# A change to a kernel

A Trainium2 kernel in Tile for eight cores. Each change is traced through the code before it is run; then its result is given, and at the end why.

## The inputs

From the reference program:

~~~python
kernel_name = 'mk_metaformer_d1_conv_nchw256_43d981'
~~~

The reference program's inputs, by name, type and shape, before any split over the cores:

~~~text
x: bfloat16 [4, 256, 64, 64]
L0_conv_w_off0: bfloat16 [27, 256, 3, 3]
L0_conv_b_off0: bfloat16 [27]
L0_conv_w0: bfloat16 [256, 256, 3, 3]
L0_conv_b0: bfloat16 [256]
L0_conv_w_off1: bfloat16 [27, 256, 3, 3]
L0_conv_b_off1: bfloat16 [27]
L0_conv_w1: bfloat16 [256, 256, 3, 3]
L0_conv_b1: bfloat16 [256]
L0_conv_w_off2: bfloat16 [27, 256, 3, 3]
L0_conv_b_off2: bfloat16 [27]
L0_conv_w2: bfloat16 [256, 256, 3, 3]
L0_conv_b2: bfloat16 [256]
L0_ffn_gate_w: bfloat16 [256, 8]
L0_ffn_gate_b: bfloat16 [8]
L0_ffn_W1: bfloat16 [8, 256, 512]
L0_ffn_b1: bfloat16 [8, 512]
L0_ffn_W2: bfloat16 [8, 512, 256]
L0_ffn_b2: bfloat16 [8, 256]
~~~

## The kernel

This version passes the check below. Parts that the changes do not touch are left out, as marked.

~~~python
import numpy as np
import ml_dtypes
import concourse.bass as bass
import concourse.tile as tile
from concourse import mybir
from concourse.kernels import custom_comms
from concourse.kernels.custom_comms.mesh import tile_mesh_allgather_device
BF = mybir.dt.bfloat16
F32 = mybir.dt.float32
I32 = mybir.dt.int32
ACT = mybir.ActivationFunctionType
ALU = mybir.AluOpType
AX = mybir.AxisListType
TOK = 2048
CH = 512
ST = 256
NS = 8
ORDER = (0, 7, 1, 6, 2, 5, 3, 4)
LA = 3
CAP = 64
LAG = 4
PAIRS = [[0, 1], [2, 3], [4, 5], [6, 7]]
def input_shard_spec():
    return {"x": (("core_a", "core_b"), None, None, None)}
def geom(layer):
    if layer == 0:
        rows, cols, halo, pitch = 12, 10, 4, 66
        ws, step = [8] + [4] * 13 + [6], 4
    else:
        rows, cols, halo, pitch = 6, 10, 2, 66
        ws, step = [10] + [8] * 7, 8
    blocks, x0 = [], -1
    for i, w in enumerate(ws):
        blocks.append((x0, w, i * step))
        x0 += w
    return rows, cols, halo, pitch, step, blocks
REACH = (3 * 63 / 64, 63 / 64, 63 / 64)
ROW_B, ROW_P, ROW_C, KROWS = 96, 97, 105, 106
P = 4 * 64 + 4
P2 = 2 * 64 + 4
F2 = 9 * P2
def constants():
    su = np.zeros((KROWS, 2, 3, 128), np.float32)
# ... lines 44 to 49 left out
    for k in range(9):
        g, a = divmod(k, 3)
        for r in range(32):
            col = 32 * a + r
            ch = 2 * k + 1 if r < 16 else 2 * k
            b27[ch, g * 128 + col] = 1
            for j in range(3):
                su[32 * j + ch, :, g, col] = 1
            for v in range(2):
                su[ROW_P + 4 * v + (a if r < 16 else 3), v, g, col] = 1
            if r < 16:
                su[ROW_C, :, g, col] = -r
                sm[ROW_C, g, col] = 40.0
            else:
                su[ROW_C, :, g, col] = (g - 1) - (r - 16)
                b27[18 + k, 384 + g * 96 + col] = 1
# ... lines 66 to 102 left out
def kernel(tc, ins, outs):
# ... lines 104 to 121 left out
    IW = 67
    GF = [nc.dram_tensor(f"image{i}", [IW * IW, 256], BF) for i in range(3)]
    LF = [nc.dram_tensor(f"rows{i}", [TOK, 256], BF) for i in range(3)]
    AF = [nc.dram_tensor(f"both{i}", [2 * TOK, 256], BF) for i in range(3)]
    HB = [geom(i)[2] * 64 for i in range(3)]
    PT = [geom(i)[3] for i in range(3)]
    HALO = [geom(i)[2] for i in range(3)]
    Lx = [nc.dram_tensor(f"lrow{i}", [(32 + 2 * HALO[i]) * PT[i], 256], BF) for i in range(3)]
    EE = [None] + [nc.dram_tensor(f"edge{i}", [6 * HB[i], 256], BF) for i in (1, 2)]
    SND = [None] + [nc.dram_tensor(f"send{i}", [2 * HB[i], 256], BF) for i in (1, 2)]
    Hd = [nc.dram_tensor(f"hat{j}", [32, 2 * F2], BF) for j in range(4)]
    cw_d = [nc.dram_tensor(f"cwd{c}", [16, CH], BF) for c in range(4)]
    from contextlib import ExitStack
    with tc.sbuf_pool(name="const", bufs=1) as cp, tc.sbuf_pool(name="keep", bufs=1) as kp, \
            tc.psum_pool(name="ps", bufs=1) as pp:
        def pst(shape, dt, tag, bufs):
            return pp.tile(shape, dt, name=tag, tag=tag, bufs=bufs)
# ... lines 139 to 141 left out
        call = cp.tile([128, cbuf.shape[1]], BF, name="call")
        nc.sync.dma_start(out=call[:], in_=c_all[:, :])
        x_c = kp.tile([128, 2, TOK], BF, name="x_c")
        xv = ins["x"].rearrange("b (cc p) h w -> p cc (b h w)", p=128)
        xh = kp.tile([128, 2, 256], BF, name="xh")
        nc.sync.dma_start(out=xh[:], in_=xv[:, :, bass.ds(32 * 64 - half * 256, 256)])
        nc.sync.dma_start(out=x_c[:, :, 0:CH], in_=xv[:, :, bass.ds(half * TOK, CH)])
        woraw0 = cp.tile([27, 2304], BF, name="woraw0")
# ... lines 150 to 152 left out
        side = cp.tile([128, 2], F32, name="side")
        nc.sync.dma_start(out=side[:], in_=c_side[bass.ds(half * 128, 128), :])
        def cst(n):
            a, b, r = coff[n]
            return call[0:r, a:b]
# ... lines 158 to 163 left out
        hi = vp.tile([KROWS, TOK], BF, name="hi")
        mhalf = cp.tile([128, 4], F32, name="mhalf")
        nc.vector.memset(mhalf[:], -0.5)
        zer = cp.tile([128, F2 // 2], BF, name="zer")
# ... lines 168 to 170 left out
        amax = cp.tile([114, 3, ST], BF, name="amax")
        nc.vector.memset(amax[96:114], 0.0)
        hrow = HALO[0] * PT[0]
        l0 = Lx[0][:, :]
        nc.gpsimd.dma_start(out=hi[96:106, :], in_=c_pos[:, :])
        nc.gpsimd.dma_start(out=bass.AP(l0.tensor, l0.offset + 64 * 256, [[66 * 256, 40], [1, 512]]), in_=zer[0:40, 0:512])
        for j in range(4):
            nc.gpsimd.dma_start(out=Hd[j][:, :].rearrange("r (q f) -> (r q) f", q=4), in_=zer[:])
        def late_zeros():
            for i in (1, 2):
                l1 = Lx[i][:, :]
                nc.gpsimd.dma_start(out=bass.AP(l1.tensor, l1.offset + 64 * 256, [[66 * 256, 36], [1, 512]]), in_=zer[0:36, 0:512])
                for b0 in (0, 5):
                    nc.gpsimd.dma_start(out=EE[i][b0 * HB[i]:(b0 + 1) * HB[i], :], in_=zer[:, 0:256])
        WT, WO, SU, SM, BB = {}, {}, {}, {}, {}
        OFFW = {}
        def fetch_off_weights(i):
            if i == 0 and not OFFW:
                woraw = woraw0
            else:
                woraw = vp.tile([27, 2304], BF, name="woraw", tag="woraw")
                nc.sync.dma_start(out=woraw[:], in_=ins[f"L0_conv_w_off{i}"].rearrange("o c a b -> o (c a b)"))
            bo = vp.tile([27, 1], BF, name="bo", tag="bo", bufs=2)
            nc.sync.dma_start(out=bo[:], in_=ins[f"L0_conv_b_off{i}"].rearrange("(o u) -> o u", u=1))
            bb = vp.tile([128, 2], F32, name="bb", tag="bb", bufs=2)
            nc.gpsimd.dma_start(out=bb[:], in_=ins[f"L0_conv_b{i}"].rearrange("(oc p) -> p oc", p=128))
            OFFW[i] = woraw, bo, bb
        def load_off_weights(i):
            woraw, bo, bb = OFFW[i]
            wo = vp.tile([128, 2, 9, 32], BF, name="wo", tag="wo", bufs=2)
            nc.vector.memset(wo[:], 0.0)
            wv = woraw[:].rearrange("o (c k) -> o k c", k=9)
            for cc in range(2):
                ps = pst([128, 9, 32], BF, "tp", 2)
                for k in range(9):
                    nc.tensor.transpose(ps[:, k, 0:27], wv[:, k, cc * 128:(cc + 1) * 128], ident[0:27, 0:27])
                nc.vector.tensor_copy(wo[:, cc, :, 0:27], ps[:, :, 0:27])
                yield
            v = 0 if i == 0 else 1
            su = vp.tile([KROWS, 3 * 128], BF, name="su", tag="su", bufs=2)
            sm = vp.tile([KROWS, 3 * 96], BF, name="sm", tag="sm", bufs=2)
            nc.vector.tensor_copy(su[:], cst("su")[:, v * 384:(v + 1) * 384])
            nc.vector.tensor_copy(sm[:], cst("sm"))
            for dst, a, n in ((su, 0, 384), (sm, 384, 288)):
                pb = pst([1, 384], F32, "tp", 2)
                nc.tensor.matmul(pb[:, 0:n], bo[:], cst("b27")[:, a:a + n], start=True, stop=True)
                nc.vector.tensor_copy(dst[96:97, :], pb[:, 0:n])
                yield
            WO[i], SU[i], SM[i], BB[i] = wo, su, sm, bb
        WRAW = {}
        def fetch_conv_weights(i):
            WRAW[i] = wp_.tile([128, 2, 2304], BF, name="wraw", tag="wraw")
            nc.sync.dma_start(out=WRAW[i][:], in_=ins[f"L0_conv_w{i}"].rearrange("(oc p) c a b -> p oc (c a b)", p=128))
        def load_conv_weights(i):
            wraw = WRAW[i]
            wt = wp_.tile([128, 2, 9, 256], BF, name="wt", tag="wt", bufs=2)
            WT[i] = wt
            for cc in range(2):
                for k0 in range(0, 9, 3):
                    ps = pst([128, 3, 256], BF, "tp", 2)
                    for k in range(3):
                        for oc in range(2):
                            wv = wraw[:, oc, :].rearrange("o (c k) -> o k c", k=9)
                            nc.tensor.transpose(ps[:, k, oc * 128:(oc + 1) * 128], wv[:, k0 + k, cc * 128:(cc + 1) * 128], ident)
                    if cc == 0:
                        nc.vector.tensor_copy(wt[:, cc, k0:k0 + 3, :], ps[:])
                    else:
                        nc.scalar.copy(wt[:, cc, k0:k0 + 3, :], ps[:])
                    yield
        def ln_tok(pool, src, ntile, eps, tokbuf, tag="tp", bufs=2):
            mv = pool.tile([128, ntile, 2], F32, name="ln_mv", tag="ln_mv", bufs=3)
            rs = pool.tile([128, ntile], F32, name="ln_rs", tag="ln_rs", bufs=3)
            nm = pool.tile([128, ntile], F32, name="ln_nm", tag="ln_nm", bufs=3)
            ps = pst([128, ntile, 256], BF, tag, bufs)
            for t in range(ntile):
                for cc in range(2):
                    nc.tensor.transpose(ps[:, t, cc * 128:(cc + 1) * 128], src(cc, t), ident)
            yield
            st = pool.tile([128, ntile, 6], F32, name="ln_st", tag="ln_st", bufs=2)
            for t in range(ntile):
                nc.vector.bn_stats(st[:, t, :], ps[:, t, :])
            for t in range(ntile):
                nc.vector.bn_aggr(mv[:, t, :], st[:, t, :])
            nc.vector.tensor_scalar(rs[:], mv[:, :, 1], eps, None, ALU.add)
            nc.gpsimd.tensor_tensor(rs[:], rs[:], mhalf[:, 0:ntile], ALU.pow)
            yield
            nc.vector.scalar_tensor_tensor(nm[:], mv[:, :, 0], -1.0, rs[:], ALU.mult, ALU.mult)
            for t in range(ntile):
                nc.scalar.activation(tokbuf[:, t, :], ps[:, t, :], ACT.Identity, bias=nm[:, t:t + 1], scale=rs[:, t:t + 1])
        FC = {}
        FC[0] = wp_.tile([128, 2, 34, 64], BF, name="fc", tag="fc", bufs=2)
        tokh = vp.tile([128, 2, 256], BF, name="tokh")
        def put_rows(i, row, n, tile_, eng):
            for t in range(n):
                dst = Lx[i][:, :]
                eng.dma_start(out=bass.AP(dst.tensor, dst.offset + (row + 2 * t) * PT[i] * 256, [[PT[i] * 256, 2], [256, 64], [1, 256]]), in_=tile_[:, t, :])
        tokT = vp.tile([128, 2, 256], BF, name="tokT")
        tokB = vp.tile([128, 2, 256], BF, name="tokB")
        def norm_halo():
            yield from ln_tok(vp, lambda cc, t: xh[:, cc, t * 128:(t + 1) * 128], 2, 1e-6, tokh, "s", 4)
            nc.vector.tensor_scalar(tokT[:], tokh[:], side[:, 0:1], None, ALU.mult)
            nc.vector.tensor_scalar(tokB[:], tokh[:], side[:, 1:2], None, ALU.mult)
            put_rows(0, 0, 2, tokT, nc.sync)
            put_rows(0, 36, 2, tokB, nc.sync)
        def norm_strip(s_):
            tok = vp.tile([128, 2, 256], BF, name="tok", tag="tok", bufs=4)
            yield from ln_tok(vp, lambda cc, t: x_c[:, cc, s_ * ST + t * 128:s_ * ST + (t + 1) * 128], 2, 1e-6, tok, "s", 4)
            put_rows(0, 4 + 4 * s_, 2, tok, nc.sync)
            yield
            ps = pst([128, 2, 256], BF, "tp", 2)
            for t in range(2):
                for cc in range(2):
                    nc.tensor.transpose(ps[:, cc, t * 128:(t + 1) * 128], tok[:, t, cc * 128:(cc + 1) * 128], ident)
            nc.vector.tensor_copy(FC[0][:, :, 1 + 4 * s_:5 + 4 * s_, :], ps[:].rearrange("p cc (y x) -> p cc y x", x=64))
        HAL = {}
        def fetch_edges(i):
            hb = HB[i]
            hal = vp.tile([128, 256], BF, name="hal", tag="hal")
            nc.sync.dma_start(out=hal[0:64, :], in_=EE[i][bass.ds(half * (2 * hb) + hb - 64, 64), :])
            nc.sync.dma_start(out=hal[64:128, :], in_=EE[i][bass.ds(half * (2 * hb) + 3 * hb, 64), :])
            dst = Lx[i][:, :]
            for row, src in ((0, half * (2 * hb)), (34, half * (2 * hb) + 3 * hb)):
                nc.sync.dma_start(out=bass.AP(dst.tensor, dst.offset + row * PT[i] * 256, [[PT[i] * 256, 2], [1, 64 * 256]]),
                                  in_=EE[i][bass.ds(src, hb), :].rearrange("(y x) c -> y (x c)", x=64))
            HAL[i] = hal
        def edges(i):
            ps = pst([128, 2, 256], BF, "tp", 2)
            if i == 0:
                top, bot = ps[:, :, 64:128], ps[:, :, 128:192]
                for cc in range(2):
                    nc.tensor.transpose(ps[:, cc, 0:128], tokT[:, 1, cc * 128:(cc + 1) * 128], ident)
                    nc.tensor.transpose(ps[:, cc, 128:256], tokB[:, 0, cc * 128:(cc + 1) * 128], ident)
            else:
                top, bot = ps[:, :, 0:64], ps[:, :, 64:128]
                for cc in range(2):
                    nc.tensor.transpose(ps[:, cc, 0:128], HAL[i][:, cc * 128:(cc + 1) * 128], ident)
            nc.vector.tensor_copy(FC[i][:, :, 0, :], top)
            nc.vector.tensor_copy(FC[i][:, :, 33, :], bot)
        SS, WN, SAMP = {}, {}, {}
        cnt = [0]
        EX = {}
        def stage_a(i, s_):
            rows, cols, halo, pitch, step, blocks = geom(i)
            nb, wp = len(blocks), rows * cols
            fc, wo = FC[i], WO[i]
            sl = slice(s_ * ST, (s_ + 1) * ST)
            pso = pst([128, ST], F32, "b", 1)
            for kx in (1, 0, 2):
                dx = kx - 1
                xa, xb = max(0, -dx), 64 - max(0, dx)
                for cc in range(2):
                    for ky in range(3):
                        pv = pso[32 * ky:32 * ky + 32, :].rearrange("p (y x) -> p y x", x=64)
                        nc.tensor.matmul(pv[:, :, xa:xb], wo[:, cc, 3 * ky + kx, :],
                                         fc[:, cc, 4 * s_ + ky:4 * s_ + ky + 4, xa + dx:xb + dx],
                                         start=(kx == 1 and cc == 0), stop=(kx == 2 and cc == 1), skip_group_check=True)
            nc.scalar.copy(hi[0:96, sl], pso[0:96, :])
            yield
            yield
            H = vp.tile([96, 3, ST], BF, name="H", tag="H", bufs=3)
            a = vp.tile([114, 3, ST], BF, name="ha", tag="ha", bufs=2)
            m = vp.tile([96, 3, ST], BF, name="hm", tag="hm", bufs=2)
            hs_ = hi[:, sl]
            pu = pst([128, 2, ST], F32, "b", 1)
            for g in range(2):
                nc.tensor.matmul(pu[0:96, g, :], SU[i][:, g * 128:g * 128 + 96], hs_, start=True, stop=True)
            nc.scalar.activation(a[0:96, 0:2, :], pu[0:96], ACT.Abs)
            yield
            p2 = pst([128, 2, ST], F32, "b", 1)
            nc.tensor.matmul(p2[0:114, 0, :], SU[i][:, 256:370], hs_, start=True, stop=True)
            nc.tensor.matmul(p2[0:96, 1, :], SM[i][:, 192:288], hs_, start=True, stop=True)
            nc.scalar.activation(a[0:114, 2, :], p2[0:114, 0, :], ACT.Abs)
            nc.scalar.activation(m[:, 2, :], p2[0:96, 1, :], ACT.Sigmoid)
            yield
            pm = pst([128, 2, ST], F32, "b", 1)
            for g in range(2):
                nc.tensor.matmul(pm[0:96, g, :], SM[i][:, g * 96:(g + 1) * 96], hs_, start=True, stop=True)
            nc.scalar.activation(m[:, 0:2, :], pm[0:96], ACT.Sigmoid)
            nc.vector.tensor_scalar(H[:], a[0:96], 1.0, 0.0, ALU.subtract, ALU.min)
            yield
            nc.vector.tensor_tensor(H[:], H[:], m[:], ALU.mult)
            hd = Hd[cnt[0] % 4][:, :]
            cnt[0] += 1
            F = 9 * P
            def hap(off, ap):
                return bass.AP(hd.tensor, hd.offset + off, ap)
            for g in range(3):
                if i == 0:
                    nc.sync.dma_start(out=hap(3 * g * P, [[P + 1, 3], [F, 32], [1, ST]]), in_=H[:, g, :])
                else:
                    for h in range(2):
                        nc.sync.dma_start(out=hap(h * F2 + 3 * g * P2, [[P2 + 1, 3], [2 * F2, 32], [1, 128]]), in_=H[:, g, h * 128:(h + 1) * 128])
            nc.vector.tensor_tensor(amax[96:114, i, :], amax[96:114, i, :], a[96:114, 2, :], ALU.max)
            yield
            if i == 0:
                Ex = vp.tile([128, F], BF, name="Ex", tag="Ex", bufs=3)
                nc.sync.dma_start(out=Ex[0:wp, :], in_=hap(0, [[0, rows], [F, cols], [1, F]]))
                S = vp.tile([128, F], BF, name="S", tag="S", bufs=4)
                nc.sync.dma_start(out=S[0:wp, :], in_=hap(16 * F, [[F, rows], [0, cols], [1, F]]))
            else:
                Ex = vp.tile([128, F2], BF, name="Ex", tag="Ex", bufs=3)
                S = vp.tile([128, F2], BF, name="S", tag="S", bufs=4)
                for h in range(2):
                    nc.sync.dma_start(out=Ex[64 * h:64 * h + wp, :], in_=hap(h * F2, [[0, rows], [2 * F2, cols], [1, F2]]))
                    nc.sync.dma_start(out=S[64 * h:64 * h + wp, :], in_=hap((32 + 5 * h) * F2, [[2 * F2, rows], [0, cols], [1, F2]]))
                    for t in (Ex, S):
                        nc.sync.dma_start(out=t[64 * h + wp:64 * h + 64, :], in_=hap(0, [[2 * F2, 64 - wp], [1, F2]]))
            SS[i, s_], EX[i, s_] = S, Ex
        def windows(i, s_):
            rows, cols, halo, pitch, step, blocks = geom(i)
            nb, wp = len(blocks), rows * cols
            w = vp.tile([128, nb, 256], BF, name="win", tag="win", bufs=3)
            src = Lx[i][:, :]
            base = src.offset + 4 * s_ * pitch * 256
            for h in range(1 if i == 0 else 2):
                for r in range(rows):
                    a = 64 * h + cols * r
                    eng = nc.gpsimd if h == 0 else nc.sync
                    eng.dma_start(out=w[a:a + cols, :, :],
                                        in_=bass.AP(src.tensor, base + (2 * h + r) * pitch * 256, [[256, cols], [256 * step, nb], [1, 256]]))
            WN[i, s_] = w
        def stage_m(i, s_):
            rows, cols = geom(i)[0:2]
            wp, S = rows * cols, SS[i, s_]
            n = P if i == 0 else P2
            if i > 0:
                wp = 128
            for q in range(3):
                qs = slice(3 * n * q, 3 * n * (q + 1))
                nc.vector.tensor_tensor(S[0:wp, qs], EX[i, s_][0:wp, qs], S[0:wp, qs], ALU.mult)
                yield
        def stage_s(i, s_):
            rows, cols, halo, pitch, step, blocks = geom(i)
            wp = rows * cols
            samp = vp.tile([128, 2, 9, 264], BF, name="samp", tag="samp", bufs=2)
            SAMP[i, s_] = samp
            w, S = WN[i, s_], SS[i, s_]
            groups = []
            for bi, b in enumerate(blocks):
                if not groups or sum(x[1] for _, x in groups[-1]) + b[1] > 14:
                    groups.append([])
                groups[-1].append((bi, b))
            Sv = S[0:wp].rearrange("p (k t) -> p k t", k=9)
            for gr in groups:
                xs, nt = gr[0][1][0], sum(x[1] for _, x in gr)
                for cc in range(2):
                    ps = pst([128, CH], F32, "s", 4)
                    pv = ps[:, 0:36 * nt].rearrange("p (k y x) -> p k y x", y=4, x=nt)
                    for bi, (x0, nx, wx0) in gr:
                        rhs = Sv[:, :, x0 + 1:x0 + 2]
                        rhs = bass.AP(rhs.tensor, rhs.offset, [list(rhs.ap[0]), [P, 9], [64, 4], [1, nx]])
                        nc.tensor.matmul(pv[:, :, :, x0 - xs:x0 - xs + nx], w[0:wp, bi, cc * 128:(cc + 1) * 128], rhs, start=True, stop=True)
                    dst = samp[:, cc, :, :].rearrange("p k (y x) -> p k y x", x=66)[:, :, :, xs + 1:xs + 1 + nt]
                    if cc == 0:
                        nc.scalar.copy(dst, pv)
                    else:
                        nc.vector.tensor_copy(dst, pv)
                    yield
        def stage_s2(i, s_):
            rows, cols, halo, pitch, step, blocks = geom(i)
            wp = rows * cols
            samp = vp.tile([128, 2, 9, 264], BF, name="samp", tag="samp", bufs=2)
            SAMP[i, s_] = samp
            w, S = WN[i, s_], SS[i, s_]
            for lo, hi_ in ((0, 3), (3, 6), (6, 8)):
                xs, nt = blocks[lo][0], sum(b[1] for b in blocks[lo:hi_])
                pv = [[pst([128, CH], F32, "s", 4)[:, 0:18 * nt].rearrange("p (k y x) -> p k y x", y=2, x=nt) for h in range(2)] for cc in range(2)]
                for cc in range(2):
                    for bi in range(lo, hi_):
                        x0, nx, wx0 = blocks[bi]
                        for h in range(2):
                            rhs = S[64 * h:64 * h + wp, x0 + 1:x0 + 2]
                            rhs = bass.AP(rhs.tensor, rhs.offset, [list(rhs.ap[0]), [P2, 9], [64, 2], [1, nx]])
                            nc.tensor.matmul(pv[cc][h][:, :, :, x0 - xs:x0 - xs + nx], w[64 * h:64 * h + wp, bi, cc * 128:(cc + 1) * 128], rhs, start=True, stop=True)
                for cc in range(2):
                    for h in range(2):
                        dst = samp[:, cc, :, :].rearrange("p k (y x) -> p k y x", x=66)[:, :, 2 * h:2 * h + 2, xs + 1:xs + 1 + nt]
                        if h == 0:
                            nc.scalar.copy(dst, pv[cc][h])
                        else:
                            nc.vector.tensor_copy(dst, pv[cc][h])
                        yield
        def stage_c(i, s_):
            samp, wt, bb = SAMP[i, s_], WT[i], BB[i]
            sl = slice(s_ * ST, (s_ + 1) * ST)
            if i < 2 and s_ == ORDER[0]:
                FC[i + 1] = wp_.tile([128, 2, 34, 64], BF, name="fc", tag="fc", bufs=2)
            ps = pst([128, 2, ST], F32, "c", 1)
            for oc in range(2):
                n = 0
                for k in range(9):
                    for cc in range(2):
                        nc.tensor.matmul(ps[:, oc, :], wt[:, cc, k, oc * 128:(oc + 1) * 128], samp[:, cc, k, :].rearrange("p (y x) -> p y x", x=66)[:, :, k % 3:k % 3 + 64], start=(n == 0), stop=(n == 17))
                        n += 1
                        yield
            for oc in range(2):
                if i < 2:
                    nc.scalar.activation(FC[i + 1][:, oc, 1 + 4 * s_:5 + 4 * s_, :], ps[:, oc, :].rearrange("p (y x) -> p y x", x=64), ACT.Relu, bias=bb[:, oc:oc + 1])
                else:
                    rl = vp.tile([128, ST], BF, name="rl", tag="rl", bufs=2)
                    nc.scalar.activation(rl[:], ps[:, oc, :], ACT.Relu, bias=bb[:, oc:oc + 1])
                    nc.gpsimd.tensor_tensor(x_c[:, oc, sl], rl[:], x_c[:, oc, sl], ALU.add)
        def stage_t(i, s_):
            if i == 2:
                return
            tok = vp.tile([128, 2, 256], BF, name="tok", tag="tok", bufs=4)
            ps = pst([128, 2, 256], BF, "tp", 2)
            for t in range(2):
                y = 1 + 4 * s_ + 2 * t
                for cc in range(2):
                    nc.tensor.transpose(ps[:, t, cc * 128:(cc + 1) * 128], FC[i + 1][:, cc, y:y + 2, :].rearrange("p y x -> p (y x)"), ident)
            nc.vector.tensor_copy(tok[:], ps[:])
            if s_ == 0:
                nc.gpsimd.dma_start(out=SND[i + 1][0:128, :], in_=tok[:, 0, :])
            if s_ == 7:
                nc.gpsimd.dma_start(out=SND[i + 1][128:256, :], in_=tok[:, 1, :])
                custom_comms.collective(tc, "AllGather", ALU.bypass, PAIRS, ins=[SND[i + 1][:, :]],
                                        outs=[EE[i + 1][HB[i + 1]:5 * HB[i + 1], :]])
            put_rows(i + 1, 2 + 4 * s_, 2, tok, nc.gpsimd)
        def pull(gen, k):
            for _ in range(k):
                next(gen, None)
        def drain(gen):
            for _ in gen:
                pass
        gw = gp.tile([128, 2, 8], BF, name="gw")
        gb = gp.tile([1, 8], BF, name="gb")
        ones1 = gp.tile([1, 128], BF, name="ones1")
        b1 = gp.tile([128, 8, 4], F32, name="b1")
        b1r = gp.tile([32, 128], BF, name="b1r")
        b2 = gp.tile([8, 256], BF, name="b2")
        def fetch_gate():
            nc.sync.dma_start(out=gw[:], in_=ins["L0_ffn_gate_w"].rearrange("(dc p) e -> p dc e", p=128))
            nc.sync.dma_start(out=gb[:], in_=ins["L0_ffn_gate_b"].rearrange("(u e) -> u e", u=1))
            nc.sync.dma_start(out=b1r[:], in_=ins["L0_ffn_b1"].rearrange("e (hc p) -> (e hc) p", p=128))
            nc.sync.dma_start(out=b2[:], in_=ins["L0_ffn_b2"][:, :])
        def gate_consts():
            nc.vector.memset(ones1[:], 1.0)
            psb = pst([128, 32], BF, "tp", 2)
            nc.tensor.transpose(psb[:], b1r[:], ident[0:32, 0:32])
            nc.vector.tensor_copy(b1[:].rearrange("p e h -> p (e h)"), psb[:])
        W1, W2 = {}, {}
        def put_expert(e, flat):
            W1[e] = flat[:, 0:1024].rearrange("p (dc h) -> p dc h", dc=2)
            W2[e] = flat[:, 1024:2048].rearrange("p (hc d) -> p hc d", hc=4)
            nc.sync.dma_start(out=W1[e], in_=ins["L0_ffn_W1"][e, :, :].rearrange("(dc p) h -> p dc h", p=128))
            nc.sync.dma_start(out=W2[e], in_=ins["L0_ffn_W2"][e, :, :].rearrange("(hc p) d -> p hc d", p=128))
        XN, CWT, CWB, FTOK, POS = {}, {}, {}, {}, {}
        omax = gp.tile([128, 4], F32, name="omax")
        def base(c, t):
            return (c if t < 2 else 7 - c) * ST + (t % 2) * 128
        def gate(c):
            tok = gp.tile([128, 4, 256], BF, name="ftok", tag="ftok", bufs=4)
            ln = ln_tok(gp, lambda cc, t: x_c[:, cc, base(c, t):base(c, t) + 128], 4, 1e-5, tok)
            pull(ln, 1)
            yield
            pull(ln, 1)
            yield
            yield
            yield
            drain(ln)
            yield
            yield
            xn = gp.tile([128, 2, CH], BF, name="xn", tag="xn", bufs=2)
            for q in range(2):
                ps = pst([128, 2, 256], BF, "tp", 2)
                for t in range(2):
                    for cc in range(2):
                        nc.tensor.transpose(ps[:, cc, t * 128:(t + 1) * 128], tok[:, 2 * q + t, cc * 128:(cc + 1) * 128], ident)
                nc.vector.tensor_copy(xn[:, :, q * 256:(q + 1) * 256], ps[:])
                yield
            psl = pst([128, 4, 8], F32, "tp", 2)
            for t in range(4):
                for cc in range(2):
                    nc.tensor.matmul(psl[:, t, :], xn[:, cc, t * 128:(t + 1) * 128], gw[:, cc, :], start=(cc == 0), stop=False)
                nc.tensor.matmul(psl[:, t, :], ones1[:], gb[:], start=False, stop=True)
            yield
            lg = gp.tile([128, 4, 8], F32, name="lg", tag="lg", bufs=2)
            nc.vector.tensor_copy(lg[:], psl[:])
            mx = gp.tile([128, 4], F32, name="mx", tag="mx", bufs=2)
            nc.vector.reduce_max(mx[:], lg[:], axis=AX.X)
            ex = gp.tile([128, 4, 8], F32, name="exl", tag="exl", bufs=2)
            nc.vector.tensor_tensor(ex[:], lg[:], mx[:].unsqueeze(2).to_broadcast((128, 4, 8)), ALU.subtract)
            yield
            sg = gp.tile([128, 4, 8], F32, name="sg", tag="sg", bufs=2)
            nc.scalar.activation(sg[:], ex[:], ACT.Sigmoid)
            yield
            nc.vector.tensor_scalar(ex[:], sg[:], -1.0, 1.0, ALU.mult, ALU.add)
            nc.vector.reciprocal(ex[:], ex[:])
            nc.vector.tensor_tensor(ex[:], sg[:], ex[:], ALU.mult)
            sm_ = gp.tile([128, 4], F32, name="sme", tag="sme", bufs=2)
            nc.vector.reduce_sum(sm_[:], ex[:], axis=AX.X)
            nc.vector.reciprocal(sm_[:], sm_[:])
            nc.vector.tensor_tensor(ex[:], ex[:], sm_[:].unsqueeze(2).to_broadcast((128, 4, 8)), ALU.mult)
            gt = gp.tile([128, 4, 8, 8], F32, name="gt", tag="gt", bufs=2)
            eq = gp.tile([128, 4, 8, 8], F32, name="eq", tag="eq", bufs=2)
            B4 = (128, 4, 8, 8)
            pf = ex[:].unsqueeze(2).to_broadcast(B4)
            pe = ex[:].unsqueeze(3).to_broadcast(B4)
            nc.vector.tensor_tensor(gt[:], pf, pe, ALU.is_gt)
            nc.vector.tensor_tensor(eq[:], pf, pe, ALU.is_equal)
            nc.vector.tensor_tensor(eq[:], eq[:], tri.rearrange("p (e f) -> p e f", f=8).unsqueeze(1).to_broadcast(B4), ALU.mult)
            nc.vector.tensor_add(gt[:], gt[:], eq[:])
            yield
            rk = gp.tile([128, 4, 8], F32, name="rk", tag="rk", bufs=2)
            nc.vector.reduce_sum(rk[:], gt[:], axis=AX.X)
            nc.vector.tensor_scalar(rk[:], rk[:], 1.5, None, ALU.is_lt)
            cwp = gp.tile([128, 4, 16], BF, name="cwp", tag="cwp", bufs=4)
            selb = gp.tile([128, 4, 8], BF, name="selb", tag="selb", bufs=2)
            nc.vector.tensor_tensor(cwp[:, :, 0:8], ex[:], rk[:], ALU.mult)
            nc.vector.tensor_copy(selb[:], rk[:])
            yield
            yield
            psp = pst([128, 4, 8], F32, "tp", 2)
            for t in range(4):
                nc.tensor.matmul(psp[:, t, :], cst("before"), selb[:, t, :], start=True, stop=True)
            pos1 = gp.tile([128, 4, 8], F32, name="pos1", tag="pos1", bufs=2)
            nc.vector.scalar_tensor_tensor(pos1[:], psp[:], 1.0, rk[:], ALU.add, ALU.mult)
            nc.vector.tensor_copy(cwp[:, :, 8:16], pos1[:])
            nc.vector.reduce_max(omax[:, c:c + 1], pos1[:].rearrange("p t e -> p (t e)"), axis=AX.X)
            yield
            yield
            cwT = gp.tile([16, CH], BF, name="cwT", tag="cwT", bufs=4)
            ps = pst([16, 512], BF, "tp", 2)
            for t in range(4):
                nc.tensor.transpose(ps[:, t * 128:(t + 1) * 128], cwp[:, t, :], ident)
            nc.vector.tensor_copy(cwT[:], ps[:])
            nc.sync.dma_start(out=cw_d[c][:, :], in_=cwT[:])
            FTOK[c], POS[c] = tok, cwp
            XN[c], CWT[c] = xn, cwT
        items = [(i, s_) for i in range(3) for s_ in ORDER]
        from itertools import chain
# ... lines 603 to 605 left out
        LNS = {s_: norm_strip(s_) for s_ in ORDER}
# ... lines 607 to 635 left out
        for _ in range(6):
# ... lines 637 to 645 left out
        def pause(k):
            for _ in range(k):
                yield
        def edges_gen(i):
            edges(i)
            yield
            yield
        extra = iter(())
        for n in range(len(items) + 1):
            q = n % 8
            i = n // 8
            sgen = (stage_s if n < 8 else stage_s2)(*items[n]) if n < len(items) else iter(())
            cgen = stage_c(*items[n - 1]) if n > 0 else iter(())
            agen = iter(())
            if n + LA < len(items):
# ... lines 661 to 663 left out
            if i < 2:
# ... lines 665 to 667 left out
                if q == 1:
                    extra = chain(extra, load_off_weights(i + 1), load_conv_weights(i + 1))
            mgen = stage_m(*items[n + 1]) if n + 1 < len(items) else iter(())
            for k, _ in enumerate(sgen):
                if k == 1 and n >= 2:
                    stage_t(*items[n - 2])
                pull(cgen, 4 if k else 0)
                pull(agen, 1)
                pull(extra, 1)
# ... lines 677 to 688 left out
            if n in (14, 15):
                if n == 14:
                    w01 = wp_.tile([128, 2, 2304], BF, name="wraw", tag="wraw")
                put_expert(n - 14, w01[:, n - 14, :])
            if n in (17, 18):
                if n == 17:
                    w23 = wp_.tile([128, 2, 9, 256], BF, name="wt", tag="wt", bufs=2)
                    w45 = wp_.tile([128, 2, 34, 64], BF, name="fc", tag="fc", bufs=2)
                    w67 = wp_.tile([128, 2, 2048], BF, name="w67")
# ... lines 698 to 706 left out
        far = kp.tile([114, 1], BF, name="far")
        fmax = kp.tile([114, 3], F32, name="fmax")
        onesq = kp.tile([114, 128], BF, name="onesq")
        fsum = kp.tile([128, 16], BF, name="fsum")
        fall = kp.tile([128, 8, 16], BF, name="fall")
        ftot = kp.tile([128, 2], F32, name="ftot")
        fint = kp.tile([128, 1], I32, name="fint")
        ovf = kp.tile([128, 1], BF, name="ovf")
        fmx = kp.tile([128, 1], F32, name="fmx")
        nc.vector.memset(fsum[:], 0.0)
        def flags():
# ... lines 718 to 732 left out
            nc.vector.tensor_scalar(ftot[:], ftot[:], 1.0, None, ALU.min)
            nc.vector.scalar_tensor_tensor(fint[:], ftot[:, 0:1], 2.0, ftot[:, 1:2], ALU.mult, ALU.add)
        def send(fp, ot, c, strips, t0, N):
            every = fp.tile([128, 8, 2 * N], BF, name="every", tag=f"every{N}", bufs=2)
            tile_mesh_allgather_device(tc, every[:], ot[:].rearrange("p d t -> p (d t)"), "R p f -> S p R f", replica_groups=[list(range(8))])
            for b in range(4):
                for hf in range(2):
                    for j, s_ in strips:
                        y0, a = 32 * hf + 4 * s_, j * ST - t0
                        nc.sync.dma_start(out=out[b, :, y0:y0 + 4, :].rearrange("(dc p) h w -> p dc (h w)", p=128),
                                          in_=every[:, 2 * b + hf, :].rearrange("p (dc t) -> p dc t", dc=2)[:, :, a:a + ST])
        def ffn_sparse(fp):
            iotap = fp.tile([128, 1], F32, name="iotap")
            nc.vector.tensor_copy(iotap[:], cst("iotap"))
            CWP = {}
            def spread(c):
                cwb = fp.tile([128, 2, 4, CH], BF, name="cwpb", tag="cwpb", bufs=2)
                src = cw_d[c][:, :]
                for h in range(2):
                    for k in range(2):
                        nc.sync.dma_start(out=cwb[h * CAP:(h + 1) * CAP, k], in_=bass.AP(src.tensor, src.offset + (8 * k + h) * CH, [[0, CAP], [2 * CH, 4], [1, CH]]))
                CWP[c] = cwb
            def unit(acc, c, u, j):
                D = fp.tile([128, 2, 2, CAP], BF, name="D", tag="D", bufs=3)
# ... lines 757 to 759 left out
                DT = fp.tile([128, 256], BF, name="DT", tag="DT", bufs=7)
                ts_ = slice(u * 256, (u + 1) * 256)
                nc.vector.scalar_tensor_tensor(DT[:], CWP[c][:, 1, j, ts_], iotap[:], CWP[c][:, 0, j, ts_], ALU.is_equal, ALU.mult)
                yield
                px = pst([128, 2, 2, 2, CAP], F32, "tp", 2)
# ... lines 765 to 767 left out
                xg = fp.tile([128, 2, 2, 2 * CAP], BF, name="xg", tag="xg", bufs=3)
                nc.vector.tensor_copy(xg[:], px[:].rearrange("p c e t k -> p c e (t k)"))
                yield
                hs = fp.tile([128, 2, 4, 2 * CAP], BF, name="hsp", tag="hsp", bufs=3)
# ... lines 772 to 781 left out
                yg = fp.tile([128, 2, 256], BF, name="yg", tag="yg", bufs=4)
# ... lines 783 to 785 left out
                for i, t in ((0, 0), (0, 1), (1, 0), (1, 1)):
                    put = nc.scalar.copy if (i, t) == (0, 0) else nc.vector.tensor_copy
                    put(yg[i * CAP:(i + 1) * CAP, t, :], py[t * CAP:(t + 1) * CAP, i, :])
                yield
# ... lines 790 to 794 left out
            def open_acc(c, t0, t1):
                acc = [pst([128, CH], F32, t, 1) for t in ("b", "c")]
                for dc in range(2):
                    nc.tensor.matmul(acc[dc][:, t0:t1], b2[:, dc * 128:(dc + 1) * 128], CWT[c][0:8, t0:t1], start=True, stop=False, skip_group_check=True)
                return acc
            def close_acc(acc, c, t0, t1):
                N = t1 - t0
                ot = fp.tile([128, 2, N], BF, name="ot", tag=f"ot{N}", bufs=2)
                strips = [(j, s_) for j, s_ in enumerate((c, 7 - c)) if t0 <= j * ST < t1]
                for dc in range(2):
                    for j, s_ in strips:
                        a = j * ST - t0
                        nc.vector.tensor_add(ot[:, dc, a:a + ST], x_c[:, dc, s_ * ST:(s_ + 1) * ST], acc[dc][:, j * ST:(j + 1) * ST])
                send(fp, ot, c, strips, t0, N)
            jobs = []
            for c in range(4):
                for (t0, t1) in ([(0, CH)] if c < 3 else [(0, ST), (ST, CH)]):
                    for j in range(4):
                        for u in range(t0 // 256, t1 // 256):
# ... lines 814 to 843 left out
        def unit_gen(acc, c, t0, t1, u, j, unit, open_acc):
            holder = [None, None]
            g = unit(holder, c, u, j)
            for k in range(LAG + 1):
                if k == LAG:
                    if acc[c, t0] is None:
                        acc[c, t0] = open_acc(c, t0, t1)
                    holder[:] = acc[c, t0]
                next(g, None)
                yield
        def ffn(fp, todo):
            def spread(c):
                cwb = fp.tile([128, 8, CH], BF, name="cwb", tag="cwb", bufs=2)
                src = cw_d[c][:, :]
                nc.sync.dma_start(out=cwb[:], in_=bass.AP(src.tensor, src.offset, [[0, 128], [1, 8 * CH]]))
                CWB[c] = cwb
            def experts(c, t0, t1):
                N = t1 - t0
# ... lines 862 to 865 left out
                for e in range(8):
                    hs = fp.tile([128, 4, CH], BF, name="hs", tag="hs", bufs=3)
                    for hc in range(4):
# ... lines 869 to 871 left out
                        nc.scalar.activation(hs[:, hc, 0:N], ps[:, 0:N], ACT.Gelu, bias=b1[:, e, hc:hc + 1])
                        nc.vector.tensor_tensor(hs[:, hc, 0:N], hs[:, hc, 0:N], cwb[:, e, t0:t1], ALU.mult)
                    for dc in range(2):
                        for hc in range(4):
                            nc.tensor.matmul(acc[dc][:, 0:N], W2[e][:, hc, dc * 128:(dc + 1) * 128], hs[:, hc, 0:N],
                                             start=False, stop=(e == 7 and hc == 3))
                ot = fp.tile([128, 2, N], BF, name="ot", tag=f"ot{N}", bufs=2)
# ... lines 879 to 892 left out
            for c in range(4):
                if c >= 2:
                    spread(c)
                if c < 3:
                    experts(c, 0, CH)
                else:
                    experts(c, 0, ST)
                    experts(c, ST, CH)
        def general():
            hi2 = sp.tile([97, ST], BF, name="hi2")
            lo2 = sp.tile([97, ST], BF, name="lo2")
            nc.vector.memset(hi2[96:97, :], 1.0)
            nc.vector.memset(lo2[96:97, :], 0.0)
            xs = sp.tile([128, 2, TOK], BF, name="xs")
            nc.sync.dma_start(out=xs[:], in_=xv[:, :, bass.ds(half * TOK, TOK)])
            grd = sp.tile([128, 16, 18], F32, name="grd")
# ... lines 909 to 916 left out
            for t in range(16):
                tok = sp.tile([128, 1, 256], BF, name="tok", tag="tok", bufs=3)
                drain(ln_tok(sp, lambda cc, _: xs[:, cc, t * 128:(t + 1) * 128], 1, 1e-6, tok))
                nc.sync.dma_start(out=LF[0][t * 128:(t + 1) * 128, :], in_=tok[:, 0, :])
            for i in range(3):
# ... lines 922 to 925 left out
                sel = sp.tile([97, 27], BF, name="sel", tag="sel", bufs=2)
# ... lines 927 to 932 left out
                fc = sp.tile([128, 2, 34, 64], BF, name="fcg", tag="fcg")
                for j in range(17):
                    rows2 = sp.tile([128, 256], BF, name="rows2", tag="rows2", bufs=3)
# ... lines 936 to 956 left out
        def gather_tile(i, t, hi_, lo_, sel, xs, grd):
# ... lines 958 to 960 left out
            om = sp.tile([128, 27], F32, name="om", tag="om", bufs=2)
            nc.vector.tensor_copy(om[:], pom[:])
            nc.scalar.activation(om[:, 18:27], om[:, 18:27], ACT.Sigmoid)
            pos = sp.tile([128, 18], F32, name="pos", tag="pos", bufs=2)
            nc.vector.tensor_tensor(pos[:], om[:, 0:18], grd[:, t, :], ALU.add)
            nc.vector.tensor_scalar(pos[:], pos[:], 0.0, 65.0, ALU.max, ALU.min)
            pi = sp.tile([128, 18], I32, name="pi", tag="pi", bufs=2)
            pf = sp.tile([128, 18], F32, name="pf", tag="pf", bufs=2)
            up = sp.tile([128, 18], F32, name="up", tag="up", bufs=2)
# ... lines 970 to 973 left out
            fr = sp.tile([128, 2, 18], F32, name="fr", tag="fr", bufs=2)
            nc.vector.tensor_tensor(fr[:, 1, :], pos[:], pf[:], ALU.subtract)
            nc.vector.tensor_scalar(fr[:, 0, :], fr[:, 1, :], -1.0, 1.0, ALU.mult, ALU.add)
            fv, pv = fr[:].rearrange("p c (k a) -> p c k a", a=2), pf[:].rearrange("p (k a) -> p k a", a=2)
            fi = sp.tile([128, 9], F32, name="fi", tag="fi", bufs=2)
            nc.vector.scalar_tensor_tensor(fi[:], pv[:, :, 0], float(IW), pv[:, :, 1], ALU.mult, ALU.add)
            ix = sp.tile([128, 4, 9], I32, name="ix", tag="ix", bufs=2)
            wq = sp.tile([128, 4, 9], F32, name="wq", tag="wq", bufs=2)
            for q in range(4):
                a, b = divmod(q, 2)
                nc.vector.tensor_scalar(ix[:, q, :], fi[:], float(a * IW + b), None, ALU.add)
                nc.vector.tensor_tensor(wq[:, q, :], fv[:, a, :, 0], fv[:, b, :, 1], ALU.mult)
                nc.vector.tensor_tensor(wq[:, q, :], wq[:, q, :], om[:, 18:27], ALU.mult)
            smp = sp.tile([128, 2, 9, 128], BF, name="smp", tag="smp", bufs=2)
            for k in range(9):
                acc = sp.tile([128, 256], F32, name="accg", tag="accg", bufs=2)
                bfv = sp.tile([128, 256], BF, name="bfv", tag="bfv", bufs=2)
                for q in range(4):
                    px = sp.tile([128, 256], BF, name="px", tag="px", bufs=4)
                    nc.gpsimd.indirect_dma_start(out=px[:], out_offset=None, in_=GF[i][:, :],
                                                 in_offset=bass.IndirectOffsetOnAxis(ap=ix[:, q, k:k + 1], axis=0))
                    if q == 0:
                        nc.vector.tensor_scalar(acc[:], px[:], wq[:, q, k:k + 1], None, ALU.mult)
                    else:
                        nc.vector.scalar_tensor_tensor(bfv[:] if q == 3 else acc[:], px[:], wq[:, q, k:k + 1], acc[:], ALU.mult, ALU.add)
                ps = pst([128, 2, 128], BF, "tp", 2)
                for cc in range(2):
# ... lines 1001 to 1003 left out
            rl = sp.tile([128, 2, 128], BF, name="rl", tag="rl", bufs=2)
# ... lines 1005 to 1017 left out
            tok = sp.tile([128, 1, 256], BF, name="tok", tag="tok", bufs=3)
# ... lines 1019 to 1031 left out
~~~

## The check

Each version is built for the chip and then run in the instruction-level simulator with its race detector on. The run must end, and the outputs must be finite and agree with the reference within bounds. A version can fail by a data race, a semaphore race, a deadlock, NaN or inf, wrong values, a read of memory that it has not written, or a refusal by the build. The simulator fills memory that was never written with NaN and refuses most reads of bytes that still belong to an earlier tile. Tile gives a tile its slot at its first write; tiles of one tag take their slots in the order in which the code first writes them, while other ready work may be reordered; a deadlock over slots is found when the kernel is built.

## Change 1, to the kernel above

~~~diff
--- before.py
+++ after.py
@@ -336,12 +336,16 @@
                 nc.tensor.matmul(pu[0:96, g, :], SU[i][:, g * 128:g * 128 + 96], hs_, start=True, stop=True)
             nc.scalar.activation(a[0:96, 0:2, :], pu[0:96], ACT.Abs)
             yield
+            if i > 0:
+                yield
             p2 = pst([128, 2, ST], F32, "b", 1)
             nc.tensor.matmul(p2[0:114, 0, :], SU[i][:, 256:370], hs_, start=True, stop=True)
             nc.tensor.matmul(p2[0:96, 1, :], SM[i][:, 192:288], hs_, start=True, stop=True)
             nc.scalar.activation(a[0:114, 2, :], p2[0:114, 0, :], ACT.Abs)
             nc.scalar.activation(m[:, 2, :], p2[0:96, 1, :], ACT.Sigmoid)
             yield
+            if i > 0:
+                yield
             pm = pst([128, 2, ST], F32, "b", 1)
             for g in range(2):
                 nc.tensor.matmul(pm[0:96, g, :], SM[i][:, g * 96:(g + 1) * 96], hs_, start=True, stop=True)
@@ -373,8 +377,6 @@
                 for h in range(2):
                     nc.sync.dma_start(out=Ex[64 * h:64 * h + wp, :], in_=hap(h * F2, [[0, rows], [2 * F2, cols], [1, F2]]))
                     nc.sync.dma_start(out=S[64 * h:64 * h + wp, :], in_=hap((32 + 5 * h) * F2, [[2 * F2, rows], [0, cols], [1, F2]]))
-                    for t in (Ex, S):
-                        nc.sync.dma_start(out=t[64 * h + wp:64 * h + 64, :], in_=hap(0, [[2 * F2, 64 - wp], [1, F2]]))
             SS[i, s_], EX[i, s_] = S, Ex
         def windows(i, s_):
             rows, cols, halo, pitch, step, blocks = geom(i)
@@ -385,7 +387,7 @@
             for h in range(1 if i == 0 else 2):
                 for r in range(rows):
                     a = 64 * h + cols * r
-                    eng = nc.gpsimd if h == 0 else nc.sync
+                    eng = nc.gpsimd if i == 0 or 6 * h + r < 9 else nc.sync
                     eng.dma_start(out=w[a:a + cols, :, :],
                                         in_=bass.AP(src.tensor, base + (2 * h + r) * pitch * 256, [[256, cols], [256 * step, nb], [1, 256]]))
             WN[i, s_] = w
@@ -393,11 +395,10 @@
             rows, cols = geom(i)[0:2]
             wp, S = rows * cols, SS[i, s_]
             n = P if i == 0 else P2
-            if i > 0:
-                wp = 128
             for q in range(3):
                 qs = slice(3 * n * q, 3 * n * (q + 1))
-                nc.vector.tensor_tensor(S[0:wp, qs], EX[i, s_][0:wp, qs], S[0:wp, qs], ALU.mult)
+                for p in (0,) if i == 0 else (0, 64):
+                    nc.vector.tensor_tensor(S[p:p + wp, qs], EX[i, s_][p:p + wp, qs], S[p:p + wp, qs], ALU.mult)
                 yield
         def stage_s(i, s_):
             rows, cols, halo, pitch, step, blocks = geom(i)
@@ -449,7 +450,8 @@
                             nc.scalar.copy(dst, pv[cc][h])
                         else:
                             nc.vector.tensor_copy(dst, pv[cc][h])
-                        yield
+                for _ in range(4):
+                    yield
         def stage_c(i, s_):
             samp, wt, bb = SAMP[i, s_], WT[i], BB[i]
             sl = slice(s_ * ST, (s_ + 1) * ST)
~~~

### Trace

1. The diff, hunk by hunk.
   - `stage_a`: one extra `yield` before the `p2` tile and one before the `pm` tile when `i > 0`. PSUM tag "b" (bufs=1) and tiles `a`, `m`, `H`.
   - `stage_a`, tail: the DMAs into `t[64 * h + wp:64 * h + 64, :]` for `Ex` and `S` are removed (partitions 60..63 and 124..127).
   - `windows`: the issuing engine becomes gpsimd for `i == 0 or 6 * h + r < 9`, else sync. Tile `win`, DRAM `Lx[i]`.
   - `stage_m`: `wp = 128` is removed; one multiply over 128 partitions becomes two, at 0..59 and 64..123, for `i > 0`.
   - `stage_s2`: the per-copy `yield` becomes four yields after all four copies of a group. PSUM tag "s" (bufs=4), `samp`.

2. Pull budget for the longer `stage_a`. The main loop runs `for k, _ in enumerate(sgen)` with `pull(agen, 1)`.
   - In `stage_s`, layer 0 has widths [8] + 13 of 4 + [6]. Groups of at most 14 are 8+4, then four of 4+4+4, then 6. That is 6 groups times 2 `cc`, or 12 yields.
   - `stage_s2` now has 3 groups times 4, again 12.
   - The old `stage_a` had 6 yields (two after `hi`, then one each after `pu`, `p2`, `pm` and `amax`), so it ended on the 7th pull. The new one has 8 for `i > 0` and ends on the 9th, at k=8.

   Nine is within twelve, so `SS[i, s_], EX[i, s_] = S, Ex` is still set inside the trip that made the generator. How lines 661 to 663 build `agen` is left out; the printed pulls alone suffice for `stage_a`.

3. Is `SS`/`EX` set before its first use? At trip n the generator serves item n+3, while `mgen` is `stage_m(*items[n + 1])`. Trip n=5 makes item 8 = (1,0); `stage_m` on item 8 belongs to trip 7 and `stage_s2` to trip 8. The two-pull delay stays inside trip 5. Last: item 23 is made at n=20 and multiplied at n=22. Ordered with two trips to spare.

4. Tag "b", one slot. Order in a strip: `pso`, `pu`, `p2`, `pm`. The last reader of `pu` is `nc.scalar.activation(a[0:96, 0:2, :], pu[0:96], ACT.Abs)`, written before the new yield; the last reader of `p2` is the Sigmoid into `m[:, 2, :]`, also before the yield. Could another "b" tile start within a gap? The other printed user is `open_acc`, in the FFN. The last `agen` (n=20) finishes at its ninth pull, and only one `agen` exists per trip. The tiles handled between pulls are "tp" (`stage_t`, `extra`), "c" (`cgen`) and "s". No "b" slot is requested before its previous reader has been written, so no cycle.

5. The SBUF rings over the longer span. `Ex` has 3 slots: item n+3 takes the slot of item n, multiplied at trip n-1. `S` has 4: item n+3 takes the slot of item n-1, whose `stage_s2` was trip n-1. `H` (3), `ha` (2) and `hm` (2) see one strip at a time. Each new first write needs a release from code already emitted.

6. The removed fills: who reads partitions 60..63 and 124..127? For `i > 0`, `rows * cols` = 6*10 = 60. Remaining writes are `Ex[64 * h:64 * h + wp, :]` and the same rows of `S`: 0..59 and 64..123, all F2 = 9*132 = 1188 columns.
   - `stage_m` reads `S[p:p + wp, qs]` with p = 0, 64: exactly those rows. Columns: n = 132, `qs` = 0..395, 396..791, 792..1187; all written.
   - `stage_s2` reads `S[64 * h:64 * h + wp, ...]` and `w[64 * h:64 * h + wp, ...]`, again 60 rows. The last block has x0 = 57, nx = 8, so the largest column is 8*132 + 58 + 64 + 7 = 1185, below 1188.
   
   The old 128-row multiply was the only printed reader of the eight filled rows, and it went in the same change. The fills only read `Hd`, so their removal takes no wait from another consumer. Lines 677 to 688 are left out; no printed line points them at these rows.

7. Is the split multiply legal and ordered? It is a VectorE `tensor_tensor` in bf16, SBUF to SBUF, 60 partitions from 0 or from 64. Both inputs start at the same p, thus in the same quadrant; the Trainium skill, in its VectorE page, ties the two-instruction hang to an instruction whose two SBUF inputs start in different quadrants, so neither half is one. Output and second input are the same access pattern, element for element, as in the single multiply. The two halves touch disjoint partitions. For `i == 0` the tuple `(0,)` gives rows 0..119 as formerly. `yield` sits outside the inner `for p`, so `mgen` still has three yields.

8. The window engines. Layer 1: h=0, r=0..5 gives 0..5, gpsimd; h=1, r=0,1,2 gives 6,7,8, gpsimd; r=3,4,5 gives 9,10,11, sync. Destinations for the moved ones: a = 64, 74, 84, ten partitions each, up to 93; the sync ones reach 94..123. All 120 rows are still written once.
   - Ordering question: the moved reads fetch `Lx` rows 4s+2..4s+4 on the gpsimd queue, and `put_rows(..., nc.gpsimd)` writes `Lx` on that queue too. The Trainium skill, in its DMA page, warns that DMAs on one queue are not ordered and that a dependent one needs the earlier one's completion semaphore. Does sharing a queue drop a wait? Tile generates waits from access history. The h=0 reads were already gpsimd reads of gpsimd-written rows: strip s reads rows 4s..4s+5, written as 2+4s onward. The moved reads have the same producer and consumer queues over the same `Lx` tensor, so Tile must and does derive the same RAW edge.
   - Rows written by sync: `fetch_edges` writes 0, 1, 34, 35. For s=7 the moved rows are 30, 31, 32, not halo; rows 34 and 35 come with r=4,5 on sync, and are waited for as earlier.
   - Could the gpsimd queue block itself? A moved DMA waits on earlier `put_rows`, written before the window call in the unmoved order. The AllGather for a layer is issued in `stage_t` of strip 7, item 1, far ahead of strip 7's next-layer window. No wait points to a later gpsimd instruction.
   - Legality: a plain bf16 copy, ten partitions by 8 blocks by 256 contiguous elements, the form h=0 already issues from gpsimd.

9. `stage_s2`'s yields. Each group takes four "s" tiles (`pv` over cc and h), fills them, copies all four, then yields four times. The next group's four tiles come after all four copies are written, so the four slots are releasable. Widths 26, 24, 16 sum to 66; 18*26 = 468 fits 512. Every `samp` column 0..65 is still written before `cgen` reads it in the next trip.
   `pull(cgen, 4 if k else 0)` gives 44 pulls against the 36 yields of `stage_c`, finishing as it did. `stage_t` at k=1 uses "tp" and `FC`, untouched by this group. ACT and DVE copies read separate "s" tiles, and thus separate banks.

10. Weighing. No step left a fault. The riskiest new access is the multiply without the fills; it closes on `S[p:p + wp, qs]` matching the DMA rows `64 * h:64 * h + wp`. Second is the gpsimd read of freshly put `Lx` rows, closed by Tile's tracked dependency of the kind h=0 already uses. The forecast is a pass, the remaining doubt being the left-out loop lines 661 to 688.

Verdict before the run: it passes the check (chance of passing: 91 in 100).

### Result

The version passed the check.

## Why change 1 passed

A near version read memory that it had not written, or went out of bounds:

~~~text
concourse.bass_interp.WorkerFailure: Worker process crashed during simulation: 1 (exit code 1), 2 (exit code 1), 3 (exit code 1), 4 (exit code 1), 5 (exit code 1), 6 (exit code 1), 7 (exit code 1), 8 (exit code 1)
Worker 1 raised RuntimeError: Attempt to read data for sbuf tensor Ex_1837 (id: 148) accessed memory that's potentially conflicting with
- Ex_1155 (line 370, id: 123)
(The other workers' errors are in this exception's `raised`, and on stderr.)
~~~

From that version to this one:

~~~diff
--- before.py
+++ after.py
@@ -396,9 +396,8 @@
             wp, S = rows * cols, SS[i, s_]
             n = P if i == 0 else P2
-            if i > 0:
-                wp = 128
             for q in range(3):
                 qs = slice(3 * n * q, 3 * n * (q + 1))
-                nc.vector.tensor_tensor(S[0:wp, qs], EX[i, s_][0:wp, qs], S[0:wp, qs], ALU.mult)
+                for p in (0,) if i == 0 else (0, 64):
+                    nc.vector.tensor_tensor(S[p:p + wp, qs], EX[i, s_][p:p + wp, qs], S[p:p + wp, qs], ALU.mult)
                 yield
         def stage_s(i, s_):
~~~

The rule comes from the check: most reads of bytes that still belong to an earlier tile are refused. The riskiest point is the removal of the fills `t[64 * h + wp:64 * h + 64, :]`. Without them, for `i > 0`, the DMAs write only partitions 0..59 and 64..123 of `Ex` and `S` (6 * 10 = 60 rows per half). Partitions 60..63 and 124..127 are never written in the new tile, and because `Ex` cycles through three slots the bytes of 60..63 still belong to an earlier tile.

The near version kept `wp = 128`, so one multiply read `EX[i, s_][0:128, qs]`, the eight unwritten partitions included. Its message names exactly this: a read of `Ex_1837` touching memory of the earlier tile `Ex_1155`. Which strips these are is not stated; likely `Ex_1837` is a layer 1 or 2 tile.

The passing version multiplies `for p in (0,) if i == 0 else (0, 64)` over `p:p + wp`. With `wp` 60 these are precisely the written rows. `stage_s2` reads `S[64 * h:64 * h + wp, ...]` and the same rows of `w`, so the multiply was the only printed reader of the gap. Columns 0..1187 are all written. Before the change, the fills protected the 128-row multiply.

The trace in hindsight. Step 6 decided it: it matched the DMA rows with the multiply and matmul rows, and step 7 showed that both inputs start in the same quadrant. The recounts hold: 9 pulls within 12, 44 pulls against 36 yields, last column 1185 of 1188, window rows 0..59 and 64..123 in ten-row pieces. Steps 2, 4 and 8 rested partly on left-out loop lines (how `agen` is built and when `windows` is called). The pass settles, for the simulator, the doubt about lines 661 to 688 and the mixed window queues; nothing about a chip follows.

To carry over. When a change drops fills of a tile's padding partitions, check that every later read of that tile in a reused slot covers only the rows still written, and that a wide operation is narrowed to them.
